# A change to a kernel

A Trainium2 kernel in raw Bass. Each change is traced through the code before it is run; then its result is given, and at the end why.

## The inputs

From the reference program:

~~~python
kernel_name = 'mk_metaformer_d4_conv_nhwc128_r4_5825f9'
~~~

The reference program's inputs, by name, type and shape:

~~~text
x: float32 [32, 16, 16, 32]
L0_conv_w_qkv: float32 [32, 384]
L0_conv_w_out: float32 [128, 32]
L0_conv_b_out: float32 [32]
L0_conv_ln_scale: float32 [32]
L0_ffn_sigma: float32 [16]
L0_ffn_phi: float32 [1024, 16]
L0_ffn_M_u: float32 [4, 3, 32, 32]
L0_ffn_M_phi_plus: float32 [4, 16, 32, 32]
L0_ffn_M_phi_minus: float32 [4, 16, 32, 32]
L0_ffn_log_weights: float32 [4]
L0_ffn_gumbel: float32 [4]
L1_conv_Wa1: float32 [32, 16]
L1_conv_ba1: float32 [16]
L1_conv_Wa2: float32 [32, 16]
L1_conv_ba2: float32 [16]
L1_conv_Wb1: float32 [32, 16]
L1_conv_bb1: float32 [16]
L1_conv_Wb2: float32 [32, 16]
L1_conv_bb2: float32 [16]
L1_conv_ln2_g: float32 [16]
L1_conv_ln2_b: float32 [16]
L1_conv_Wg: float32 [32, 32]
L1_conv_bg: float32 [32]
L1_conv_Wz: float32 [16, 32]
L1_conv_bz: float32 [32]
L1_ffn_W: float32 [32, 32]
L1_ffn_V: float32 [32, 32]
L1_ffn_gamma: float32 [32]
L1_ffn_beta: float32 [32]
L2_conv_W: float32 [9, 32, 32]
L2_ffn_gate_w: float32 [16, 32]
L2_ffn_gate_b: float32 [16]
L2_ffn_weight1: float32 [16, 33, 128]
L2_ffn_weight2: float32 [16, 129, 32]
L3_conv_W: float32 [9, 32, 32]
L3_ffn_W: float32 [32, 32]
L3_ffn_V: float32 [32, 32]
L3_ffn_gamma: float32 [32]
L3_ffn_beta: float32 [32]
~~~

## The kernel

This version passes the check below. Parts that the changes do not touch are left out, as marked.

~~~python
# ... lines 1 to 4 stand in the diff
I32 = mybir.dt.int32
ALU = mybir.AluOpType
ACT = mybir.ActivationFunctionType
AX = mybir.AxisListType.X
P = 128
B, H, W, C = 32, 16, 16, 32
T = H * W
NQ = P // C
G = B // NQ
NT = T // NQ
CH = 4
BANK = G * T // CH
QH = NT // CH
TC = T // CH
HEADS, DH = 4, 32
KF = 16
FRACS = 4
AR = 3
# ... lines 23 to 31 left out
FILT_FROM = 5
# ... lines 33 to 35 left out
PASS = T // RES
# ... lines 37 to 39 left out
HT = T // 2
FREQ = HT
TRI_ORDER = [2, 3, 0, 1]
DFT_BANKS = [6, 7, 0, 1, 2, 0, 3, 1]
FILTER_ROWS = [(at + to, rows) for at in (0, 64)
               for to, rows in ((0, slice(0, KF)), (KF, slice(64, 64 + AR)), (KF + AR, slice(KF + AR, 64)))]
QN = 6
STRIP_Q, NQ_STRIPS, R_NORMS = 2, 2, [5, 7]
BUSY_BN = (1, 0, 2)
# ... lines 49 to 56 stand in the diff
          ("rwt1", P), ("rvt1", P), ("rgam1", 1), ("rbet1", 1), ("band1", 3 * P),
# ... lines 58 to 63 stand in the diff
        def sb(name, shape, dt=F32):
            return ctx.enter_context(nc.sbuf_tensor(name, shape, dt))
        def sem(name):
            return ctx.enter_context(nc.semaphore(name))
        xQ = sb("xQ", [P, G, T])
        xR = sb("xR", [P, NT, B])
        xN = xR[:, :, :].rearrange("p (g k) c -> p g k c", g=G)
        xn = sb("xn", [P, G * T])
        xnQ = xn[:, :].rearrange("p (g t) -> p g t", g=G)
        xnH = xR[:, :, :].rearrange("p t b -> p (t b)").rearrange("p (h g w) -> p h g w", h=H, g=G)
        sq = sb("sq", [P, 2, BANK])
        lnv = sb("lnv", [P, 2, BANK])
        rs = sb("rs", [P, 2, BANK])
        attn_scratch = sb("attn_scratch", [P, 9216])
        N_W, N_FILT, N_RAW = FREQ * 2 * C, (AR + HT) * C, FRACS * C * C
        N_TOEP, N_FFT, N_PHI = (T // 2 + T // 4 + T // 8) * C, width(W_FFT), 8 * FREQ
# ... lines 80 to 86 stand in the diff
            at, cols = 0, {}
            for part, n in parts:
                cols[part] = tile[:, at:at + n]
                at += n
            return tile, cols
        consts, c_ = pack("consts", CONSTS)
        centre = c_["centre"]
        mean32 = c_["mean32"]
        ident, ones, quarter = c_["ident"], c_["ones"], c_["quarter"]
        par16 = c_["par16"]
        w_attn, c_ = pack("w_attn", W_ATTN)
        wq = c_["wq"].rearrange("p (q n) -> p q n", q=NQ)
        wk = c_["wk"].rearrange("p (q n) -> p q n", q=NQ)
        wv_t, wo_bd, bout, lnsc = c_["wv_t"], c_["wo_bd"], c_["bout"], c_["lnsc"]
        wvo = sb("wvo", [P, NQ, P])
        wm_raw = arena[:, AT_RAW:AT_RAW + N_RAW].rearrange("p (f m) -> p f m", f=FRACS)
        w_stu, c_ = pack("w_stu", W_STU)
        phi_cols = c_["phi_cols"]
        sigma, lw, gum = c_["sigma"], c_["lw"], c_["gum"]
        sig4 = sb("sig4", [P, 1])
        odd_sig4 = sb("odd_sig4", [P, 1])
        fw = sb("fw", [P, 8, FRACS])
        filt = arena[:, AT_FILT:AT_FILT + N_FILT].rearrange("p (t e) -> p t e", e=C)
        SEG_T = [T, T // 2, T // 4, T // 8]
        SEG_AT = [None, 0, T // 2, T // 2 + T // 4]
        toep = arena[:, AT_TOEP:AT_TOEP + N_TOEP].rearrange("p (t e) -> p t e", e=C)
        c_, at_ = {}, AT_FFT
# ... lines 114 to 124 stand in the diff
        x_f = attn_scratch[:, 1024:1024 + B * FREQ].rearrange("p (g n) -> p g n", g=G)
        x_fb = attn_scratch[:, 1024:1024 + B * FREQ].rearrange("p (b f) -> p f b", b=B)
        y_f = attn_scratch[:, 5120:5120 + 2 * C * B].rearrange("p (r e b) -> p r e b", r=2, b=B)
        x_tok = attn_scratch[:, 7168:7168 + G * T].rearrange("p (g h n) -> p g h n", g=G, h=2)
        r_stu = attn_scratch[:, 1024:1024 + 2 * BANK].rearrange("p (j n) -> p j n", j=2)
        tst = sb("tst", [P, 4, CH * 16])
        w_late, c_ = pack("w_late", W_LATE)
        wa, wb, wg, bg, g2, bz = (c_[n] for n in ("wa", "wb", "wg", "bg", "g2", "bz"))
        ab_bias = c_["ab_bias"].rearrange("p (k n) -> p k n", k=2)
        wz = c_["wz"].rearrange("p (j o) -> p j o", j=8)
        wz_rows, b2 = c_["wz_rows"][0:CT, :], c_["b2"][0:CT, :]
        bz2 = sb("bz2", [P, 1])
        rwt, rvt, rgam, rbet, band = ([c_[f"{n}{i}"] for i in range(2)]
                                      for n in ("rwt", "rvt", "rgam", "rbet", "band"))
        band = [b.rearrange("p (k n) -> p k n", k=3) for b in band]
        gwc, gb, w2b = c_["gwc"], c_["gb"], c_["w2b"][0:C, :]
        w1 = arena[:, 24000:24000 + E // 2 * HID].rearrange("p (e h) -> p e h", e=E // 2)
        w2 = arena[:, 26048:26048 + E * C].rearrange("p (e o) -> p e o", e=E)
        unsettled = sb("unsettled", [1, 2], I32)
        block = ctx.enter_context(nc.Block())
        s = {}
        def S(name):
            if name not in s:
                s[name] = sem(name)
            return s[name]
# ... lines 150 to 189 left out
        def ln_centre_r(pe, i, src):
            q = i - ln_at(norm_of(i))
            for r in range(NQ):
                last = pe.matmul(bank[C * r:C * r + C, q, :], centre[:, C * q:C * q + C], src[:, :, r:T:NQ],
# ... lines 194 to 208 left out
        def centre_images(pe, k, j):
            for q in range(STRIP_Q):
                for r in range(NQ):
                    last = pe.matmul(bank[C * r:C * r + C, q, 2 * TC * j:2 * TC * j + 2 * TC],
                                     centre[:, C * q:C * q + C], xQ[:, 2 * j:2 * j + 2, r:T:NQ], start=True, stop=True)
# ... lines 214 to 226 left out
        def copy_strips(dve, src):
            for q in range(STRIP_Q, NQ):
                for r in range(NQ):
                    last = dve.tensor_copy(by_batch(strips[C * r:C * r + C, q - STRIP_Q, :]),
                                           src[C * q:C * q + C, :, r:T:NQ])
                last.then_inc(S("strips"), 1)
        def centre_tok(pe, j):
            for g in (2 * j, 2 * j + 1):
                for h in range(2):
                    at_ = 2 * (g % 2) + h
                    last = pe.matmul(bank[:, j, at_ * P:at_ * P + P], xQ[:, g, HT * h:HT * h + HT], centre,
# ... lines 238 to 245 left out
        def ln_apply_r(dve, q, i):
            dve.tensor_tensor(xn[:, :].rearrange("p (n q g) -> p q g n", g=G, q=NQ)[:, q], by_batch(bank[:, q, :]),
                              by_batch(rs[:, i % 2, :]), ALU.mult).then_inc(S("ln_applied"), 1)
# ... lines 249 to 253 left out
        def ln_rstd(act, i):
# ... lines 255 to 262 left out
            act.activation(rs[:, i % 2, :], lnv[:, i % 2, :], ACT.Exp, scale=-0.5).then_inc(S("ln_rstd"), 1)
# ... lines 264 to 269 left out
        def ln_dve(dve, k, apply=None):
            for j in range(CH):
                i = ln_at(k) + j
                dve.wait_ge(S("ln_rstd"), i + 1)
                if apply is None:
                    dve.tensor_tensor(flat(xn, j), bank[:, j, :], rs[:, i % 2, :], ALU.mult)\
# ... lines 276 to 299 left out
        U = CH * NQ
        XM_END = 12288
        at[:] = [0, arena]
        a_bd = cut(64 * 8 * 16).rearrange("p (m g i) -> p m g i", m=64, g=8)
        ab_pre = cut(2048)
        xm = cut(G * T)
# ... lines 306 to 321 left out
        z_ = cut(G * T).rearrange("p (h r n g) -> p h r n g", h=2, r=RES, g=HALF)
# ... lines 323 to 338 left out
        hid = cut(E * B).rearrange("p (two e b) -> p two e b", two=2, b=B)
        moT = cut(E * B)
        moB = cut(4 * C).rearrange("p (j o) -> p j o", o=C)
        assert at[0] + 1024 <= XM_END - G * T
        moD = cut(4 * 256).rearrange("p (j m o) -> p j m o", j=4, m=8)
        ln_src = {0: lambda j: chunkQ(xQ, j), LN_RNN: lambda j: grid_cols(xQf, j)}
        def filter_turn(i, part):
            n = 2 * (i - FILT_FROM) + part
            return [n] if 0 <= n < C // 2 else []
        def back(j, q, r):
# ... lines 349 to 352 left out
        def state_sum(i, r):
            at_r = [a[:, :, r:T:RES].rearrange("p (h g) n -> p h g n", h=2) for a in ([xsQ, xnQ][i], xQ)]
# ... lines 355 to 372 left out
        def load_x(engine, half, qs):
            gs = slice(G // 2 * half, G // 2 * half + G // 2)
            for q in qs:
                engine.dma_start(xN[C * q:C * q + C, gs, :, :],
                                 x.rearrange("(g q) (h v) w c -> q (h v w) g c", q=NQ, v=1)
                                 [q].rearrange("(r k) g c -> r g k c", k=8)[:, gs]).then_inc(S(f"x_in{half}"), 16)
        @block.sync
        def _(sp):
            def load(name, dst, src):
                sp.dma_start(dst, src).then_inc(S(name), 16)
            load_x(sp, 0, (0, 1))
            load("consts_in", consts[:, :], d["consts"])
            load_x(sp, 1, (0, 1))
            load("w_attn_in", w_attn[:, :], d["w_attn"])
            for to, rows in FILTER_ROWS:
# ... lines 388 to 394 stand in the diff
            for n in (3, 2, 1):
                for r in range(NQ):
                    sp.dma_start(toep[C * r:C * r + C, SEG_AT[n]:SEG_AT[n] + SEG_T[n], :],
                                 filt[C * n:C * n + C, AR - r:AR - r + SEG_T[n], :]).then_inc(S(f"toep{n}_in"), 16)
            sp.wait_ge(S("back_f"), 2)
            for par in range(2):
                load("w_moe", w1[64 * par:64 * par + C + 1, :, :],
                     d["w1"].rearrange("(e two) d h -> two d e h", two=2)[par])
            load("w_moe", w2[:, :, :], d["w2"][:, 0:HID, :].rearrange("e h o -> h e o"))
# ... lines 404 to 408 left out
        def _(pool):
            n = [0]
            def link(ins):
                n[0] += 1
                ins.then_inc(S("pool_step"), 1)
                pool.wait_ge(S("pool_step"), n[0])
            link(pool.memset(wvo[:, :, :], 0.0))
            pool.sem_inc(S("wvo_zero"), 1)
            link(pool.memset(filt[:, 0:AR, :], 0.0))
            pool.sem_inc(S("filt_zero"), 1)
            def q_normalise(u):
                pool.wait_ge(S("q_weight"), u + 1)
# ... lines 421 to 434 stand in the diff
                    pool.wait_ge(S("wm_scaled"), u + 2)
                    m = wm_raw[:, u + 1, :]
                    link(pool.tensor_tensor(m, m, wm_raw[:, u, :], ALU.add))
                if u == FRACS - 2:
                    pool.sem_inc(S("wm_seg"), 1)
            pool.wait_ge(S("stu_ps"), 2)
            for par in range(2):
                link(pool.memset(b_s[:, par::2, W * (1 - par):W * (1 - par) + W], 0.0))
            pool.sem_inc(S("b_zero"), 1)
            def add_states(i):
# ... lines 445 to 452 left out
                pool.sem_inc(S("x_rnn0"), 1)
# ... lines 454 to 456 left out
            pool.sem_inc(S("edges"), 1)
            def guess(i):
# ... lines 459 to 461 left out
                pool.sem_inc(S("y_guess"), 1)
# ... lines 463 to 467 left out
        def _(pe):
# ... lines 469 to 471 left out
            def keep_busy(n, k, cols=BANK):
                for _ in range(n):
                    full(bank[:, k, 0:cols], ident, consts[:, 0:cols])
            pe.wait_ge(S("wvo_zero"), 1)
            for _ in range(BUSY_START):
# ... lines 477 to 486 left out
            centre_x(3)
            def filters(m):
                if m == 0:
                    pe.wait_ge(S("phi_cols"), 1)
                    pe.wait_ge(S("wm_seg"), 1)
                    pe.wait_ge(S("phi_f"), 1)
                else:
                    pe.wait_ge(S("filt_sb"), m)
                two = [slice(64 * half, 64 * half + 64) for half in range(2)]
# ... lines 496 to 502 stand in the diff
                                    wm_raw.rearrange("p f (d e) -> p f d e", e=C)[two[half], 0, :, C // 2 * half + m],
# ... lines 504 to 509 stand in the diff
                mm(bank[:, 4, :], phi_t[:, 1, :], f_near, start=False, stop=True)
                full(bank[:, 5, :], phi_t[:, 0, :], f_near).then_inc(S("phi_f_ps"), 1)
            pe.wait_ge(S("w_attn_in"), 16)
            full(bank[:, 1, 0:P], wv_t, wo_bd).then_inc(S("wvo_ps"), 1)
            def attn_proj(u):
                j, q = divmod(u, NQ)
                pe.wait_ge(S("ln_applied"), j + 1)
                if u >= 1:
                    pe.wait_ge(S("k_exp"), u)
# ... lines 519 to 537 left out
            def attn_mid(u):
                pe.wait_ge(S("k_exp"), u + 1)
                if u == 0:
                    pe.wait_ge(S("ln_logged"), CH)
                if u >= 1:
                    pe.wait_ge(S("k_rows"), u)
                for i in range(4):
                    last = pe.transpose(bank[:, 3, i * P:(i + 1) * P], kE[:, u % 2, i * P:(i + 1) * P], ident)
                last.then_inc(S("k_tr"), 1)
            def attn_ctx(u):
# ... lines 548 to 551 left out
                for g in range(2):
                    for half in range(2):
                        for h in range(HEADS):
                            cols = slice((2 * g + half) * P + C * h, (2 * g + half) * P + C * h + C)
                            last = mm(bank[C * h:C * h + C, 6, g * C:(g + 1) * C], kN[:, u % 2, cols], vo[:, u % 2, cols],
                                      start=(half == 0), stop=(half == 1))
                last.then_inc(S("ctx_ps"), 1)
            def attn_out(j):
# ... lines 560 to 562 left out
                    pe.wait_ge(S("attn_y"), j)
                for g in range(2):
                    for q in range(NQ):
                        u = NQ * j + q
                        last = full(bank[C * q:C * q + C, 7, g * T:(g + 1) * T], cwt[:, u % (2 * NQ), g, :],
                                    qn[:, u % QN, g * T:(g + 1) * T])
                last.then_inc(S("attn_ps"), 1)
            def centre_y(j):
                pe.wait_ge(S("attn_y"), j + 1)
                ln_centre(pe, CH + j, flat(yb, j))
            for i in range(U + 3):
                if i < U:
                    attn_proj(i)
                if i == FILT_FROM - 1:
                    filter_spectra()
                if 0 <= i - 1 < U:
                    attn_mid(i - 1)
                if i < U:
                    attn_q_v(i)
                if 0 <= i - 2 < U:
                    attn_ctx(i - 2)
                if U - 4 < i <= U:
                    pe.wait_ge(S("filt_sb"), C // 2)
                    keep_busy(BUSY_DRAIN, 4)
                if i >= 3 and (i - 3) % NQ == NQ - 1:
                    attn_out((i - 3) // NQ)
                for m in filter_turn(i, 1):
                    filters(m)
                if i == U:
                    centre_y(0)
                if i == U + 1:
# ... lines 594 to 603 left out
            def transform(g):
# ... lines 605 to 609 left out
                for q in range(NQ):
                    for k in range(4):
                        last = full(bank[C * k:C * k + C, DFT_BANKS[g], FREQ * q:FREQ * q + FREQ],
                                    x_tok[:, g, k // 2, C * q:C * q + C], f_tok[:, k % 2, :])
# ... lines 614 to 652 left out
            for n in range(FREQ // NQ):
                for k in range(NQ):
                    f = FREQ // NQ * k + n
# ... lines 656 to 661 left out
            for g in range(G):
                for r in range(2):
                    for q in range(NQ):
                        last = mm(bank[C * q:C * q + C, 4 + g // 4, (g % 4) * HT:(g % 4) * HT + HT],
                                  y_f[:, r, :, NQ * g + q], f_back[:, r, :], start=(r == 0), stop=(r == 1))
                if g % 4 == 3:
                    last.then_inc(S("back_f"), 1)
            def rows_to_columns(j):
                pe.wait_ge(S("stu_rows"), j + 1)
                for r in range(NQ):
                    for q in range(NQ):
                        last = full(bank[C * q:C * q + C, j, r * P:(r + 1) * P], ident[:, C * r:C * r + C],
# ... lines 674 to 729 left out
            for m in range(8):
                pe.wait_ge(S("z_cols_sb"), m // 4 + 1)
                last = pe.transpose(bank[:, 4 + m // 4, (m % 4) * P:(m % 4 + 1) * P], z_cols[:, m * P:(m + 1) * P], ident)
# ... lines 733 to 737 left out
            for m in range(8):
                last = pe.transpose(bank[:, 6 + m // 4, (m % 4) * P:(m % 4 + 1) * P], zn[:, m * P:(m + 1) * P],
                                    ident)
# ... lines 741 to 766 left out
            def rnn(i, k):
# ... lines 768 to 778 left out
                def drive(s, h):
                    mm(place(s, h), ident, z_[:, h, s % RES, :, :], start=True, stop=False)
# ... lines 781 to 796 left out
                full(bank[0:1, 0, 0:1], moved[:, 1:2], ones[:, 0:1]).then_inc(S("settled_sum"), 1)
# ... lines 798 to 801 left out
                with pe.If(by_steps != 0):
                    with pe.Fori(0, PASS) as n8:
                        for r in range(RES):
                            mm(bank[:, 6 + r % 2, 0:G], ident, z_[:, :, r, bass.ds(n8, 1), :], start=True, stop=False)
# ... lines 806 to 808 left out
                    if i == 1:
                        pe.wait_ge(S("y_step1"), T + 1)
                        for r in range(RES):
                            if r >= 1:
                                pe.wait_ge(S("rows_again"), r)
                            for g in range(G):
                                to = bank[0:PASS, 4 + g // HALF, (g % HALF) * P:(g % HALF + 1) * P]
                                mm(to, y_[:, g // HALF, r, 1:PASS + 1, g % HALF], ident, start=True, stop=False)
                                last = mm(to, xQ[:, g, r:T:RES], ident, start=False, stop=True)
# ... lines 818 to 820 left out
            def scan(i, k):
# ... lines 822 to 829 left out
                def rows_back(j, rs_):
                    for r in rs_:
                        for q in range(NQ):
                            last = full(bank[C * q:C * q + C, j, r * P:(r + 1) * P], ident[:, C * r:C * r + C],
# ... lines 834 to 839 left out
                for h in range(1, H):
# ... lines 841 to 845 left out
                    j, turn = h // 4 - 1, h % 4
                    if j >= 0 and turn < 2:
                        rows_back(j, (2 * turn, 2 * turn + 1))
                    elif j >= 0 and turn == 3:
# ... lines 850 to 867 left out
            def experts():
                pe.wait_ge(S("ln_applied"), ln_at(7))
                for j in range(4):
                    for gg in range(2):
                        last = full(bank[64 * gg:64 * gg + 64, 4 + j // 2, (j % 2) * T:(j % 2 + 1) * T],
# ... lines 873 to 876 left out
                for g in range(G):
                    for h in range(2):
                        m = 2 * g + h
                        last = pe.transpose(bank[:, m // 4, (m % 4) * P:(m % 4 + 1) * P],
                                            xmQ[:, g, h * P:(h + 1) * P], ident)
                last.then_inc(S("xtok_ps"), 1)
                keep_busy(BUSY_EXPERTS[0], 7)
                for half in range(2):
                    for j in (2 * half, 2 * half + 1):
                        pe.wait_ge(S("pm"), j + 1)
                        for h in range(2):
                            m = 2 * j + h
                            last = pe.transpose(bank[:, 6 + half, (m % 4) * P:(m % 4 + 1) * P],
                                                pm[:, j, h * P:(h + 1) * P], ident)
# ... lines 891 to 893 left out
                    pe.wait_ge(S("pmt"), half + 1)
                    for g in range(4 * half, 4 * half + 4):
# ... lines 896 to 902 left out
                for e in range(E):
                    half = slice(64 * (e % 2), 64 * (e % 2) + C + 1)
                    last = full(bank[:, 2 + e % 2, e // 2 * B:(e // 2 + 1) * B], w1[half, e // 2, :],
                                pool_[half, e // 2, :])
# ... lines 907 to 912 left out
                for g in range(G):
                    pe.wait_ge(S("eo_bd"), g // 4 + 1)
                    last = full(bank[:, 4 + g // 2, (g % 2) * T:(g % 2 + 1) * T],
# ... lines 916 to 927 left out
        def _(act):
            n = [0]
            def link(ins):
                n[0] += 1
                ins.then_inc(S("act_step"), 1)
                act.wait_ge(S("act_step"), n[0])
            def lnexp():
                act.preload_act_table_set("natural_log_exp_and_others")
            def filter_setup():
# ... lines 937 to 940 left out
                link(act.activation(sig4[:, :], sigma, ACT.Ln))
                link(act.activation(sig4[:, :], sig4[:, :], ACT.Exp, scale=0.25))
                for at, sign in ((0, 1.0), (32, -1.0), (64, 1.0), (96, -1.0)):
                    last = act.activation(odd_sig4[at:at + 32, :], sig4[at:at + 32, :], ACT.Copy, scale=sign)
                last.then_inc(S("sig4"), 1)
            for half in range(2):
                load_x(act, half, (2, 3))
# ... lines 948 to 956 left out
            for q in range(NQ):
                rows = slice(C * q, C * q + C)
                last = act.activation(wvo[rows, q, :], bank[rows, 1, 0:P], ACT.Copy, scale=DH ** -0.5 / T)
            last.then_inc(S("wvo"), 1)
            ln_rstd(act, 2)
            def a_k(u):
# ... lines 963 to 965 left out
                for g in range(2):
                    last = act.activation(kE[:, u % 2, g * T:(g + 1) * T], bank[:, 0, g * T:(g + 1) * T], ACT.Exp,
# ... lines 968 to 970 left out
            def a_v(u):
# ... lines 972 to 974 left out
                act.activation(vo[:, u % 2, :], bank[:, 1, :], ACT.Copy).then_inc(S("v_sb"), 1)
# ... lines 976 to 980 left out
            def a_kn(u):
# ... lines 982 to 984 left out
                act.activation(kN[:, u % 2, :], bank[:, 3, :], ACT.Copy).then_inc(S("k_rows"), 1)
# ... lines 986 to 988 left out
            def a_filters(m):
                act.wait_ge(S("filt_ps"), m + 1)
                act.activation(filt[:, AR:, m::C // 2].rearrange("p t e -> p e t"), bank[:, 4:6, 2 * FREQ:2 * FREQ + HT],
                               ACT.Copy)
                act.activation(w_f[:, m::C // 2, :], bank[:, 4:6, 0:2 * FREQ], ACT.Copy).then_inc(S("filt_sb"), 1)
            for i in range(U + 3):
                if i in (2, 3):
                    act.wait_ge(S("w_spec_in"), 16 * len(FILTER_ROWS))
                    act.wait_ge(S("fw_done"), 1)
                    for n_ in (2 * i - 4, 2 * i - 3):
                        act.activation(wm_raw[:, n_, :], wm_raw[:, n_, :], ACT.Copy, scale=fw[:, 7, n_:n_ + 1])\
                            .then_inc(S("wm_scaled"), 1)
                if 0 <= i - 1 < U:
                    a_q(i - 1)
                    a_kn(i - 1)
# ... lines 1004 to 1011 stand in the diff
                if i == 0:
                    ln_rstd(act, 3)
                if i < U:
                    a_v(i)
                if i == 0:
                    filter_setup()
                for m in filter_turn(i, 1):
                    a_filters(m)
                if i == U + 1:
# ... lines 1021 to 1030 left out
            def tok_rstd(j):
                act.wait_ge(S("tok_sum"), j + 1)
                js = slice(16 * j, 16 * j + 16)
                link(act.activation(tst[:, 1, js], tst[:, 0, js], ACT.Ln, bias=LN_TOK, scale=1.0 / C))
                act.activation(tst[:, 2, js], tst[:, 1, js], ACT.Exp, scale=-0.5).then_inc(S("tok_rstd"), 1)
            def keep_spectrum(g):
                act.wait_ge(S("x_f_ps"), g + 1)
                act.activation(x_f[:, g, :], bank[:, DFT_BANKS[g], :], ACT.Copy).then_inc(S("x_f_act"), 1)
# ... lines 1039 to 1056 left out
            def keep_rows(j):
                act.wait_ge(S("stu_ps"), j + 1)
                act.activation(r_stu[:, j, :], bank[:, 6 + j, :], ACT.Copy).then_inc(S("stu_rows"), 1)
# ... lines 1060 to 1075 left out
            def blocks_of_a(gs):
                for g in gs:
                    ins = act.activation(a_bd[:, :, g, :], a_s.rearrange("p (m i) -> p m i", i=16), ACT.Copy,
                                         scale=par16[:, g:g + 1])
# ... lines 1080 to 1092 left out
            for k in range(2):
                act.wait_ge(S("z_cols"), k + 1)
                act.activation(flat(z_cols, k), bank[:, 4 + k, :], ACT.Copy).then_inc(S("z_cols_sb"), 1)
# ... lines 1096 to 1098 left out
            link(act.activation(zst[:, 2, :], zst[:, 1, :], ACT.Ln, bias=LN_TOK, scale=1.0 / CT))
            act.activation(zst[:, 3, :], zst[:, 2, :], ACT.Exp, scale=-0.5).then_inc(S("z_rstd"), 1)
            act.wait_ge(S("z_tr"), 1)
            act.activation(zT[:, :], bank[:, 6:8, :], ACT.Copy).then_inc(S("z_t"), 1)
            ln_act(act, LN_RNN)
            def rnn(i, k):
                act.wait_ge(S("bn_var"), i + 1)
                link(act.activation(rst[:, 5:6], bank[:, 5, 0:1], ACT.Ln, bias=LN_TOK))
                act.activation(rst[:, 6:7], rst[:, 5:6], ACT.Exp, scale=-0.5).then_inc(S("bn_rstd"), 1)
# ... lines 1108 to 1120 left out
                with act.If(by_steps != 0):
                    act.wait_ge(S("x_early"), RES * (i + 1))
                    act.sem_inc(S(f"y_step{i}"), 1)
# ... lines 1124 to 1129 left out
                    act.wait_ge(S(f"y_step{i}"), T + 1)
                    if i == 1:
                        act.wait_ge(S("stored"), 16 * NQ)
                        for r in range(RES):
                            act.wait_ge(S("sums_again"), r + 1)
                            for h in range(2):
                                for q in range(NQ):
                                    last = act.activation(
                                        xN[C * q:C * q + C, HALF * h:HALF * h + HALF, r, :],
                                        bank[0:PASS, 4 + h, :].rearrange("p (g m) -> p g m", g=HALF)[:, :, C * q:C * q + C],
                                        ACT.Copy)
# ... lines 1141 to 1145 left out
                act.sem_inc(S("y_final"), 1)
# ... lines 1147 to 1154 left out
            def expert_exp(j):
                act.wait_ge(S("moe_max"), j // 2 + 1)
                act.activation(ex[:, j, :], bank[:, 4 + j // 2, (j % 2) * T:(j % 2 + 1) * T], ACT.Exp,
                               bias=mo[:, 52 + j:53 + j], accum_out=mo[:, 4 + j:5 + j]).then_inc(S("moe_exp"), 1)
            def expert_share(j):
                act.wait_ge(S("moe_exp"), j + 1)
                act.wait_ge(S("moe_sum"), j + 1)
                act.activation(ex[:, j, :], ex[:, j, :], ACT.Copy, scale=mo[:, 8 + j:9 + j]).then_inc(S("moe_share"), 1)
# ... lines 1163 to 1171 left out
            act.activation(xtok.rearrange("p g h n -> p (g h n)"), bank[:, 0:4, :].rearrange("p k n -> p (k n)"), ACT.Copy).then_inc(S("xtok"), 1)
            act.wait_ge(S("pmt_ps"), 1)
            act.activation(pmt[:, 0:2].rearrange("p j h n -> p (j h n)"), bank[:, 6, :], ACT.Copy).then_inc(S("pmt"), 1)
            act.preload_act_table_set("gelu_and_others")
            act.wait_ge(S("pool_ps"), 1)
            for q in range(2):
                for par in range(2):
                    last = act.activation(pooled_to(q, par), pooled_of(q, par), ACT.Copy)
            last.then_inc(S("pooled"), 1)
            act.wait_ge(S("hid_ps"), 1)
            act.activation(hid.rearrange("p two e b -> p two (e b)"), bank[:, 2:4, 0:E // 2 * B], ACT.Gelu)\
# ... lines 1183 to 1189 left out
        def _(dve):
            n = [0]
            def link(ins):
                n[0] += 1
                ins.then_inc(S("dve_step"), 1)
                dve.wait_ge(S("dve_step"), n[0])
# ... lines 1196 to 1201 left out
            def apply_x(j):
                dve.wait_ge(S("ln_rstd"), j + 1)
                dve.tensor_tensor(flat(xn, j), bank[:, centre_bank(j), :], rs[:, j % 2, :], ALU.mult)\
                    .then_inc(S("ln_applied"), 1)
            def fraction_logits():
                dve.wait_ge(S("w_stu_in"), 16 * len(FILTER_ROWS))
                link(dve.tensor_tensor(fw[:, 0, :], lw, gum, ALU.add))
                dve.tensor_reduce(out=fw[:, 2, 0:1], in_=fw[:, 0, :], axis=AX, op=ALU.max, negate=True)\
                    .then_inc(S("fw_z"), 1)
            def fraction_weights():
                dve.wait_ge(S("fw_exp"), 1)
                link(dve.reciprocal(fw[:, 2, 2:3], fw[:, 2, 1:2]))
                link(dve.tensor_scalar(fw[:, 3, :], fw[:, 1, :], fw[:, 2, 2:3], None, ALU.mult))
                link(dve.tensor_reduce(out=fw[:, 2, 3:4], in_=fw[:, 3, :], axis=AX, op=ALU.max))
                link(dve.tensor_scalar(fw[:, 4, :], fw[:, 3, :], fw[:, 2, 3:4], None, ALU.is_equal))
                link(dve.memset(fw[:, 5, :], 0.0))
                for f in range(1, FRACS):
# ... lines 1219 to 1223 left out
            def v_k(u):
                dve.wait_ge(S("k_ps"), u + 1)
                dve.tensor_reduce(out=nkm[:, 2 * u:2 * u + 2],
                                  in_=bank[:, 0, :].rearrange("p (g t) -> p g t", g=2),
                                  axis=AX, op=ALU.max, negate=True).then_inc(S("k_max"), 1)
            def v_q(u):
                dve.wait_ge(S("q_ps"), u + 1)
                link(dve.tensor_reduce(out=qm[:, u % 2, :], in_=bank[:, 2, :].rearrange("p (k r) -> p k r", r=32),
                                       axis=AX, op=ALU.max, negate=True, apply_transpose=True))
# ... lines 1233 to 1237 left out
            def v_qw(u):
                dve.wait_ge(S("q_exp"), u + 1)
                link(dve.tensor_reduce(out=qz[:, u % 2, :], in_=qe[:, u % 2, :].rearrange("p (k r) -> p k r", r=32),
                                       axis=AX, op=ALU.add, apply_transpose=True))
# ... lines 1242 to 1247 left out
            def v_ctx(u):
# ... lines 1249 to 1253 left out
                dve.tensor_tensor(cwt[:, u % (2 * NQ), :, :], bank[:, 6, 0:2 * C].rearrange("p (g c) -> p g c", g=2), rz,
                                  ALU.mult).then_inc(S("ctx_sb"), 1)
            for i in range(U + 2):
                if i < U:
# ... lines 1258 to 1261 left out
                if 0 <= i - 1 < U:
                    v_qw(i - 1)
                if i < U:
# ... lines 1265 to 1270 left out
                if 0 <= i - 2 < U:
                    v_ctx(i - 2)
            def attn_apply(j, i):
                dve.tensor_tensor(flat(xn, j), bank[:, j, :], rs[:, i % 2, :], ALU.mult).then_inc(S("ln_applied"), 1)
                dve.wait_ge(S("ln_applied"), i + 1)
                dve.scalar_tensor_tensor(out=flat(xQf, j), in0=flat(xn, j), scalar=lnsc,
                                         in1=flat(xQf, j), op0=ALU.mult, op1=ALU.add).then_inc(S("x_attn"), 1)
            ln_dve(dve, 1, attn_apply)
            def tok_sum(j):
                dve.wait_ge(S("tok_squared"), j + 1)
                dve.tensor_reduce(out=tst[:, 0, 16 * j:16 * j + 16], in_=sq_t[:, j % 2, :].rearrange("p (m c) -> p m c", c=C),
                                  axis=AX, op=ALU.add).then_inc(S("tok_sum"), 1)
            def tok_apply(j):
                dve.wait_ge(S("tok_rstd"), j + 1)
                r_ = tst[:, 2, 16 * j:16 * j + 16].rearrange("p (m o) -> p m o", o=1).to_broadcast([P, 16, C])
                dve.tensor_tensor(x_tok[:, 2 * j:2 * j + 2, :, :].rearrange("p g h (q c) -> p (g h q) c", c=C),
                                  bank[:, j, :].rearrange("p (m c) -> p m c", c=C), r_, ALU.mult).then_inc(S("x_tok"), 1)
# ... lines 1288 to 1290 left out
            def rows_apply(a):
                i = ln_at(2) + a
                dve.wait_ge(S("ln_rstd"), i + 1)
                dve.tensor_tensor(xn[:, BANK * a:BANK * a + BANK].rearrange("p (n q g) -> p q g n", q=NQ, g=G),
                                  bank[:, CH + a, :].rearrange("p (q g n) -> p q g n", q=NQ, g=G),
                                  rs[:, i % 2, :].rearrange("p (q g n) -> p q g n", q=NQ, g=G), ALU.mult)\
# ... lines 1297 to 1312 left out
            for half in range(2):
                dve.wait_ge(S("back_f"), half + 1)
                late = xQ[:, 4 * half:4 * half + 4, HT:T]
                last = dve.tensor_tensor(late, bank[:, 4 + half, :].rearrange("p (g t) -> p g t", g=4), late, ALU.add)
# ... lines 1317 to 1322 left out
            def twice(j, i):
                h4 = xnH[:, 4 * j:4 * j + 4, :, :].rearrange("p h g w -> p g h w")
                for out_ in (xm.rearrange("p (w g h) -> p g h w", w=W, g=G)[:, :, 4 * j:4 * j + 4, :], h4):
                    last = dve.tensor_tensor(out_, bank[:, j, :].rearrange("p (g h w) -> p g h w", g=G, w=W),
                                             rs[:, i % 2, :].rearrange("p (g h w) -> p g h w", g=G, w=W), ALU.mult)
# ... lines 1328 to 1338 left out
            def add_ab_bias(k, half):
                dve.wait_ge(S("ab_ps"), 2 * k + (half if k else 1 - half) + 1)
                first = 4 * k + 2 * half
                return dve.tensor_tensor(pre4[:, 32 * half:32 * half + 32, :],
                                         bank[:, first:first + 2, :].rearrange("p k (m n) -> p (k m) n", n=2 * CT),
# ... lines 1344 to 1347 left out
            for k in range(2):
# ... lines 1349 to 1354 left out
                dve.tensor_tensor((b_in if k else a_in).rearrange("p (m c) -> p m c", c=CT), pre4[:, :, 0:CT], pre4[:, :, CT:2 * CT],
                                  ALU.mult).then_inc(S(["a_in", "b_in"][k]), 1)
            dve.wait_ge(S("a_s"), 1)
            for g in range(ACT_BD, 8):
                last = dve.tensor_scalar(a_bd[:, :, g, :], a_s.rearrange("p (m i) -> p m i", i=16),
                                         par16[:, g:g + 1], None, ALU.mult)
# ... lines 1361 to 1364 left out
            link(dve.tensor_reduce(out=zst[:, 0, :], in_=zp, axis=AX, op=ALU.add))
            link(dve.tensor_scalar(zst[:, 0, :], zst[:, 0, :], -1.0 / CT, None, ALU.mult))
# ... lines 1367 to 1370 left out
            dve.tensor_scalar(wz[:, :, :], wz[:, :, :], g2, None, ALU.mult).then_inc(S("wz_g"), 1)
            dve.wait_ge(S("z_sq"), 1)
            dve.tensor_reduce(out=zst[:, 1, :], in_=z4[1], axis=AX, op=ALU.add).then_inc(S("z_var"), 1)
# ... lines 1374 to 1376 left out
            dve.tensor_tensor(zn.rearrange("p (m c) -> p m c", c=CT), zc.rearrange("p (m c) -> p m c", c=CT), zr,
                              ALU.mult).then_inc(S("z_n"), 1)
            dve.wait_ge(S("gate"), 1)
            dve.wait_ge(S("bz2"), 1)
            def add_triangle(k):
                dve.wait_ge(S("tri_ps"), k + 1)
                xc = grid_cols(xQf, k)
                link(dve.scalar_tensor_tensor(out=flat(upd, k), in0=bank[:, k, :], scalar=bz2[:, :], in1=flat(gate, k),
                                              op0=ALU.add, op1=ALU.mult))
                dve.tensor_tensor(xc, xc, flat(upd, k).rearrange("p (j n) -> p n j", j=4), ALU.add)\
                    .then_inc(S("x_tri"), 1)
            def normalise_cols(k):
                n = ln_at(LN_RNN) + k
                dve.wait_ge(S("ln_rstd"), n + 1)
                dve.tensor_tensor(flat(xn, k), bank[:, k, :], rs[:, n % 2, :], ALU.mult).then_inc(S("ln_applied"), 1)
# ... lines 1392 to 1402 left out
            def rnn(i, k):
# ... lines 1404 to 1409 left out
                dve.scalar_tensor_tensor(out=rst[:, 2:3], in0=rst[:, 1:2], scalar=rst[:, 1:2], in1=mv[:, 1:2],
                                         op0=ALU.mult, op1=ALU.add).then_inc(S("bn_var_in"), 1)
                link(dve.tensor_copy(rst[:, 0:1], bank[:, 4, 0:1]))
                dve.wait_ge(S("bn_rstd"), i + 1)
                link(dve.tensor_tensor(rst[:, 7:8], rst[:, 6:7], rgam[i], ALU.mult))
                link(dve.scalar_tensor_tensor(out=rst[:, 9:10], in0=rst[:, 7:8], scalar=rst[:, 0:1], in1=rbet[i],
                                              op0=ALU.mult, op1=ALU.subtract))
                for r in range(RES):
                    for h in range(2):
# ... lines 1419 to 1424 left out
                        last = dve.tensor_scalar(z_r, wx_r, rst[:, 7:8], rst[:, 9:10], ALU.mult, ALU.subtract)
# ... lines 1426 to 1450 left out
                link(dve.tensor_reduce(out=moved[:, 0:1], in_=y_old.rearrange("p h n g -> p (h n g)"), axis=AX, op=ALU.max,
# ... lines 1452 to 1460 left out
            def scan(i, k):
# ... lines 1462 to 1475 left out
                def normalise(j):
                    n = ln_at(k + 1) + j
                    dve.wait_ge(S("ln_rstd"), n + 1)
                    dve.tensor_tensor([tokens(xmQ, j), by_batch(flat(xm, j))][i], by_batch(bank[:, j, :]),
                                      by_batch(rs[:, n % 2, :]), ALU.mult)\
# ... lines 1481 to 1497 left out
            def experts():
                for half in range(2):
                    two = slice(2 * half, 2 * half + 2)
                    dve.wait_ge(S("gate_l"), half + 1)
                    link(dve.tensor_reduce(out=mo[:, two], in_=bank[:, 4 + half, :].rearrange("p (j t) -> p j t", j=2),
                                           axis=AX, op=ALU.max, negate=True))
                    dve.scalar_tensor_tensor(out=mo[:, 52 + 2 * half:54 + 2 * half], in0=mo[:, two], scalar=gb,
# ... lines 1505 to 1539 left out
                for half in range(2):
                    js = slice(2 * half, 2 * half + 2)
                    dve.tensor_tensor(moD[:, js, :, :],
                                      moB[:, js, :].rearrange("p j (m o) -> p j m o", m=1).to_broadcast([P, 2, 8, C]),
                                      par16.rearrange("p (j m o) -> p j m o", j=1, o=1).to_broadcast([P, 2, 8, C]),
                                      ALU.mult).then_inc(S("eo_bd"), 1)
# ... lines 1546 to 1553 left out
def lay_out(x, **w):
    import numpy as np
    w = {k: np.asarray(v) for k, v in w.items()}
    f = np.float32
    def blocks(m, n=NQ):
        r, c = m.shape
        out = np.zeros((n * r, n * c), f)
# ... lines 1561 to 1563 left out
    def by_block(m):
        out = np.zeros((NQ, C, NQ, m.shape[-1]), f)
        for q in range(NQ):
            out[q, :, q] = m[q] if m.ndim == 3 else m
        return out.reshape(P, -1)
    def rows(v, n=P):
        return np.tile(v.reshape(1, -1), (n, 1))
    def column(v):
        return np.tile(v.reshape(-1, 1), (P // v.size, 1))
    def padded(m):
        return np.concatenate([m, np.zeros((P - m.shape[0], m.shape[1]), f)])
    def gather(parts, table):
        for name, n in parts:
            assert table[name].shape == (P, n), (name, table[name].shape)
        return np.ascontiguousarray(np.concatenate([table[n] for n, _ in parts], axis=1))
    eye = np.eye(P, dtype=f)
    mean = blocks(np.full((C, C), 1.0 / C, f))
    consts = {"centre": blocks(np.eye(C, dtype=f) - f(1.0 / C)), "mean32": mean, "ident": eye,
              "quarter": np.tile(np.eye(C, dtype=f) / NQ, (NQ, NQ)), "ones": np.ones((P, 1), f),
              "par16": np.kron(np.eye(8, dtype=f), np.ones((16, 1), f))}
    qkv = w["L0_conv_w_qkv"]
    attn = {"wv_t": np.tile(qkv[:, 2 * P:].T, (1, NQ)),
            "wo_bd": by_block(w["L0_conv_w_out"].reshape(HEADS, C, C)),
            "wk": by_block(qkv[:, P:2 * P]), "wq": by_block(qkv[:, 0:P]),
            "bout": column(w["L0_conv_b_out"]), "lnsc": column(w["L0_conv_ln_scale"])}
    spec = np.zeros((P, FRACS, C, C), f)
# ... lines 1590 to 1614 stand in the diff
            "wb": blocks(np.concatenate([t["Wb1"], t["Wb2"]], axis=1)), "wg": blocks(t["Wg"]),
            "ab_bias": rows(np.concatenate([t["ba1"], t["ba2"], t["bb1"], t["bb2"]])), "bg": column(t["bg"]),
            "wz": blocks(t["Wz"], 8), "wz_rows": padded(np.tile(t["Wz"], (1, NQ))), "g2": column(t["ln2_g"]),
            "b2": column(t["ln2_b"]), "bz": column(t["bz"])}
    for i, (cell, scan) in enumerate((("L1_ffn_", "L2_conv_W"), ("L3_ffn_", "L3_conv_W"))):
        band = np.zeros((NQ, C, 3, NQ, C), f)
        for p in range(NQ):
            for b in range(3):
                for r in range(NQ):
                    k = 4 * (b - 1) + p - r + 4
                    if 0 <= k < TAPS:
                        band[p, :, b, r] = w[scan][k]
        late |= {f"rwt{i}": blocks(w[cell + "W"].T), f"rvt{i}": blocks(w[cell + "V"].T),
                 f"rgam{i}": column(w[cell + "gamma"]), f"rbet{i}": column(w[cell + "beta"]),
                 f"band{i}": band.reshape(P, -1)}
# ... lines 1630 to 1636 stand in the diff
    import concourse.bacc as _bacc
    from concourse import mybir as _mybir
    from concourse.bass_utils import run_bass_kernel_spmd as _run
    nc = _bacc.Bacc("TRN2", target_bir_lowering=False, num_devices=1)
    arrays, args = {}, {}
    for name, a in lay_out(**inputs).items():
        arrays[f"in_{name}"] = _np.ascontiguousarray(a)
        args[name] = nc.dram_tensor(f"in_{name}", a.shape, _mybir.dt.from_np(a.dtype), kind="ExternalInput").ap()
    args["out"] = nc.dram_tensor("out_0", (B, H, W, C), _mybir.dt.float32, kind="ExternalOutput").ap()
# ... lines 1646 to 1648 left out
~~~

## The check

Each version is built for the chip and then run in the instruction-level simulator with its race detector on. The run must end, and the outputs must be finite and agree with the reference within bounds. A version can fail by a data race, a semaphore race, a deadlock, NaN or inf, wrong values, a read of memory that it has not written, or a refusal by the build. The simulator fills memory that was never written with NaN and refuses most reads of bytes that still belong to an earlier tile.

## Change 1, to the kernel above

~~~diff
--- before.py
+++ after.py
@@ -1,4 +1,6 @@
+import math
 from contextlib import ExitStack
+import numpy as np
 import concourse.bass as bass
 from concourse import mybir
 F32 = mybir.dt.float32
@@ -49,8 +51,8 @@
 SETTLED = 2.0 ** -20
 CONSTS = [("centre", P), ("mean32", P), ("ident", P), ("quarter", P), ("ones", 1), ("par16", 8)]
 W_ATTN = [("wv_t", P), ("wo_bd", P), ("wk", NQ * P), ("wq", NQ * P), ("bout", 1), ("lnsc", 1)]
-W_STU = [("phi_cols", HT), ("sigma", 1), ("lw", FRACS), ("gum", FRACS)]
-W_FFT = [("phi_t", 2 * P), ("altern", 1), ("f_far", 4 * FREQ), ("f_near", 4 * FREQ), ("f_tok", 2 * FREQ), ("f_back", 2 * HT)]
+W_STU = [("phi_cols", T), ("sigma", 1), ("lw", FRACS), ("gum", FRACS)]
+W_FFT = [("far", 4 * FREQ), ("near", 4 * FREQ), ("tok", 2 * FREQ), ("back", 2 * HT)]
 W_LATE = [("wa", P), ("wb", P), ("wg", P), ("ab_bias", 4 * CT), ("bg", 1), ("wz", 8 * C), ("wz_rows", P), ("g2", 1),
           ("b2", 1), ("bz", 1),
           ("rwt0", P), ("rvt0", P), ("rgam0", 1), ("rbet0", 1), ("band0", 3 * P),
@@ -58,6 +60,17 @@
           ("gwc", NQ * E), ("gb", 1), ("w2b", E)]
 def width(parts):
     return sum(n for _, n in parts)
+def fourier():
+    turn = 2.0 * math.pi * np.outer(np.arange(HT), np.arange(FREQ)) / T
+    cos, sin, flip = np.cos(turn), np.sin(turn), (-1.0) ** np.arange(HT)
+    first = np.arange(FREQ) == 0
+    inner, middle = np.where(first, 0.0, sin), np.where(first, flip[:, None], cos)
+    near = np.concatenate([cos, -inner, inner, middle], axis=1)
+    parts = {"near": near, "far": near * np.tile((-1.0) ** np.arange(FREQ), 4),
+             "tok": np.concatenate([cos, np.where(first, flip[:, None], -sin)], axis=1),
+             "back": np.concatenate([np.where(first[:, None], 1.0, 2.0) * cos.T,
+                                     np.where(first[:, None], flip, -2.0 * sin.T)], axis=1) / T}
+    return np.concatenate([parts[n] for n, _ in W_FFT], axis=1).astype(np.float32)
 def build(nc, force_steps=False, **d):
     x, out = d["x"], d["out"]
     with ExitStack() as ctx:
@@ -80,7 +93,7 @@
         AT_FILT, AT_RAW = N_W, N_W + N_FILT
         AT_TOEP = AT_RAW + N_RAW
         AT_FFT = AT_TOEP + N_TOEP
-        arena = sb("arena", [P, max(AT_FFT + N_FFT + N_PHI, 27744)])
+        arena = sb("arena", [P, max(AT_FFT + N_FFT + N_PHI + T, 26560)])
         bank = ctx.enter_context(nc.psum_tensor("bank", [P, 8, BANK], F32))
         def pack(name, parts):
             tile = sb("sb_" + name, [P, width(parts)])
@@ -114,11 +127,12 @@
         for part, n_ in W_FFT:
             c_[part] = arena[:, at_:at_ + n_]
             at_ += n_
-        phi_t = c_["phi_t"].rearrange("p (k n) -> p k n", k=2)
-        altern, f_far, f_near = c_["altern"], c_["f_far"], c_["f_near"]
-        f_tok = c_["f_tok"].rearrange("p (r f) -> p r f", r=2)
-        f_back = c_["f_back"].rearrange("p (r t) -> p r t", r=2)
+        f_far, f_near = c_["far"], c_["near"]
+        f_tok = c_["tok"].rearrange("p (r f) -> p r f", r=2)
+        f_back = c_["back"].rearrange("p (r t) -> p r t", r=2)
         phi_f = arena[:, at_:at_ + N_PHI]
+        phi_t = arena[:, at_ + N_PHI:at_ + N_PHI + T].rearrange("p (k n) -> p k n", k=2)
+        w_fft = nc.inline_tensor(fourier(), "fourier").ap()
         w_f = arena[:, 0:N_W].rearrange("p (e n) -> p e n", e=C)
         w_fr = arena[:, 0:N_W].rearrange("p (e r f) -> p f r e", e=C, r=2)
         sq_t = attn_scratch[:, 0:2 * BANK].rearrange("p (k n) -> p k n", k=2)
@@ -388,7 +402,7 @@
                 load("w_stu_in", w_stu[to:to + rows.stop - rows.start, :], d["w_stu"][rows, :])
             for to, rows in FILTER_ROWS:
                 load("w_spec_in", wm_raw[to:to + rows.stop - rows.start, :, :].rearrange("p f m -> p (f m)"), d["w_spec"][rows, :])
-            load("w_fft_in", arena[:, AT_FFT:AT_FFT + N_FFT], d["w_fft"])
+            load("w_fft_in", arena[:, AT_FFT:AT_FFT + N_FFT], w_fft)
             load("w_late_in", w_late[:, :], d["w_late"])
             sp.wait_ge(S("filt_zero"), 1)
             sp.wait_ge(S("filt_sb"), C // 2)
@@ -421,14 +435,9 @@
                 link(pool.tensor_tensor(qn[:, u % QN, :], qe[:, u % 2, :], qn[:, u % QN, :], ALU.mult))
                 pool.sem_inc(S("q_norm"), 1)
             pool.wait_ge(S("sig4"), 1)
-            link(pool.tensor_scalar(phi_cols[:, 0:HT:2], phi_cols[:, 0:HT:2], sig4[:, :], None, ALU.mult))
-            link(pool.tensor_scalar(phi_cols[:, 1:HT:2], phi_cols[:, 1:HT:2], odd_sig4[:, :], None, ALU.mult))
+            link(pool.tensor_scalar(phi_cols[:, 0:T:2], phi_cols[:, 0:T:2], sig4[:, :], None, ALU.mult))
+            link(pool.tensor_scalar(phi_cols[:, 1:T:2], phi_cols[:, 1:T:2], odd_sig4[:, :], None, ALU.mult))
             pool.sem_inc(S("phi_cols"), 1)
-            pool.wait_ge(S("w_fft_in"), 16)
-            for two in range(2):
-                minus = phi_t[:, :, 64 * two + 32:64 * two + 32 + KF]
-                link(pool.tensor_scalar(minus, minus, altern, None, ALU.mult))
-            pool.sem_inc(S("phi_t"), 1)
             for u in range(U):
                 q_normalise(u)
                 if u < FRACS - 1:
@@ -496,7 +505,7 @@
                 for half in range(2):
                     full(bank[:, 4 + half, 2 * FREQ:2 * FREQ + HT],
                          wm_raw.rearrange("p f (d e) -> p (f d) e", e=C)[two[half], :, C // 2 * half + m],
-                         phi_cols[two[half], :])
+                         phi_cols[two[half], 0:HT])
                 for k in range(4):
                     for half in range(2):
                         last = full(bank[C * k:C * k + C, 4 + half, 0:2 * FREQ],
@@ -504,6 +513,10 @@
                                     phi_f[two[half], 2 * FREQ * k:2 * FREQ * k + 2 * FREQ])
                 last.then_inc(S("filt_ps"), 1)
             def filter_spectra():
+                pe.wait_ge(S("phi_cols"), 1)
+                for k in range(2):
+                    last = pe.transpose(bank[:, 4, k * HT:(k + 1) * HT], phi_cols[:, k * HT:(k + 1) * HT], ident)
+                last.then_inc(S("phi_t_ps"), 1)
                 pe.wait_ge(S("w_fft_in"), 16)
                 pe.wait_ge(S("phi_t"), 1)
                 mm(bank[:, 4, :], phi_t[:, 0, :], f_far, start=True, stop=False)
@@ -1004,8 +1017,10 @@
                 if i < U:
                     a_k(i)
                 if i == FILT_FROM - 1:
+                    act.wait_ge(S("phi_t_ps"), 1)
+                    act.activation(phi_t, bank[:, 4, 0:T].rearrange("p (k n) -> p k n", k=2), ACT.Copy).then_inc(S("phi_t"), 1)
                     act.wait_ge(S("phi_f_ps"), 1)
-                    act.activation(phi_f, bank[:, 4:6, :].rearrange("p k n -> p (k n)"), ACT.Copy, scale=sig4[:, :])\
+                    act.activation(phi_f, bank[:, 4:6, :].rearrange("p k n -> p (k n)"), ACT.Copy)\
                         .then_inc(S("phi_f"), 1)
                 for m in filter_turn(i, 0):
                     a_filters(m)
@@ -1590,25 +1605,11 @@
     spec[0:KF] = w["L0_ffn_M_phi_plus"].transpose(1, 0, 2, 3)
     spec[32:32 + KF] = w["L0_ffn_M_phi_minus"].transpose(1, 0, 2, 3)
     spec[64:64 + AR] = w["L0_ffn_M_u"].transpose(1, 0, 2, 3)
-    phi, sigma = np.zeros((P, HT), f), np.ones((P, 1), f)
-    phi_t = np.zeros((T, 2, 64), f)
+    phi, sigma = np.zeros((P, T), f), np.ones((P, 1), f)
     for k in (0, 32):
-        phi[k:k + KF] = w["L0_ffn_phi"][0:HT].T
+        phi[k:k + KF] = w["L0_ffn_phi"][0:T].T
         sigma[k:k + KF, 0] = w["L0_ffn_sigma"]
-        phi_t[:, :, k:k + KF] = w["L0_ffn_phi"][0:T, None, :]
     phi[64:64 + AR, 0:AR] = np.eye(AR, dtype=f)
-    phi_t[0:AR, :, KF:KF + AR] = np.eye(AR, dtype=f)[:, None, :]
-    turn = 2.0 * np.pi * np.outer(np.arange(HT), np.arange(FREQ)) / T
-    cos, sin, flip = np.cos(turn), np.sin(turn), (-1.0) ** np.arange(HT)
-    top = np.where(np.arange(FREQ) == 0, 0.0, 1.0)
-    middle = np.where(np.arange(FREQ) == 0, flip[:, None], cos)
-    near = np.concatenate([cos, -sin * top, sin * top, middle], axis=1)
-    far = near * np.tile((-1.0) ** np.arange(FREQ), 4)
-    tok = np.concatenate([cos, np.where(np.arange(FREQ) == 0, flip[:, None], -sin)], axis=1)
-    back = np.stack([np.where(top[:, None] > 0, 2.0, 1.0) * cos.T, np.where(top[:, None] > 0, -2.0 * sin.T, flip)], axis=1) / T
-    fft = {"phi_t": phi_t.reshape(2, HT, P).transpose(1, 0, 2).reshape(HT, 2 * P), "altern": flip[:, None].astype(f),
-           "f_far": far.astype(f), "f_near": near.astype(f), "f_tok": tok.astype(f),
-           "f_back": back.reshape(FREQ, 2 * HT).astype(f)}
     stu = {"phi_cols": phi, "sigma": sigma, "lw": rows(w["L0_ffn_log_weights"]), "gum": rows(w["L0_ffn_gumbel"])}
     t = {k[len("L1_conv_"):]: v for k, v in w.items() if k.startswith("L1_conv_")}
     late = {"wa": blocks(np.concatenate([t["Wa1"], t["Wa2"]], axis=1)),
@@ -1630,7 +1631,7 @@
     late |= {"gwc": blocks(w["L2_ffn_gate_w"].T), "gb": column(w["L2_ffn_gate_b"]),
              "w2b": padded(w["L2_ffn_weight2"][:, HID, :].T)}
     return {"x": np.asarray(x), "consts": gather(CONSTS, consts), "w_attn": gather(W_ATTN, attn),
-            "w_stu": gather(W_STU, stu), "w_fft": gather(W_FFT, fft), "w_spec": spec.reshape(P, -1), "w_late": gather(W_LATE, late),
+            "w_stu": gather(W_STU, stu), "w_spec": spec.reshape(P, -1), "w_late": gather(W_LATE, late),
             "w1": w["L2_ffn_weight1"], "w2": w["L2_ffn_weight2"]}
 def kernel(**inputs):
     import numpy as _np
~~~

### Trace

1. The hunks in order.
- Imports: `math` and a module-level `np`.
- Tables: `phi_cols` grows from HT to T columns. `W_FFT` loses `phi_t` and `altern`, and its parts are renamed far, near, tok, back.
- New `fourier()` builds a [128, 1536] table on the host.
- Arena: the size becomes max(AT_FFT + N_FFT + N_PHI + T, 26560).
- Views: `phi_t` moves behind `phi_f`, and `w_fft` is an inline tensor.
- SP: `w_fft_in` loads from that tensor.
- Pool: `phi_cols` is scaled over T columns. The wait on `w_fft_in`, the two `minus` multiplies and the `phi_t` increment go.
- PE filters: reads `phi_cols[..., 0:HT]`.
- PE `filter_spectra`: waits `phi_cols`, makes two transposes into bank 4, increments `phi_t_ps`.
- ACT at i = 4: waits `phi_t_ps`, copies bank 4 to `phi_t`, increments `phi_t`. The `phi_f` copy loses its `scale=sig4`.
- `lay_out`: phi has T columns, and the FFT tables and the `w_fft` input go.

2. Host table. `turn` is [128, 128]. `first` marks column 0. `near` is cos, -inner, inner, middle, 4·128 = 512 columns. The old `-sin * top`, `sin * top` and `middle` give the same values. `far` multiplies by the same alternating row. `tok` and `back` have 256 columns each, and `back` places its two parts side by side, as the old stack and reshape did. The concatenation follows `W_FFT`, so the order agrees with the views. The width is 512 + 512 + 256 + 256 = 1536 = `width(W_FFT)`. This closes at `for n, _ in W_FFT`.

3. Arena extents. N_W = 8192, N_FILT = 131·32 = 4192, N_RAW = 4096 and N_TOEP = 224·32 = 7168, so AT_FFT = 23648. The tables end at 25184, `phi_f` ends at 26208 and `phi_t` at 26464. `w1` starts at 24000. The gate output `bank[64 * gg:64 * gg + 64` holds NQ·E rows, so E = 16. HID is 128, since the output of the matmul with `w1` fills `bank[:, ...]`, so `w1` ends at 25024. `w2` runs from 26048 to 26048 + 16·32 = 26560, which is the constant in the max. Do the printed views fit 26560 columns? They do. Some `cut` lines are left out, so their extents cannot be summed. The arena shrinks by 1184 columns and `w_stu` grows by 128, so total space falls.

4. Reuse of the arena by `w1` and `w2`. SP waits `sp.wait_ge(S("back_f"), 2)` first. PE increments that after its `f_back` reads, which come after its reads of `phi_t` and `phi_f`. ACT's write of `phi_t` would precede PE's read through semaphore `phi_t`. Closed by the `back_f` wait.

5. Scaling. Transposing `phi_cols` gives a [t, p] layout. The loads in `FILTER_ROWS` put plus phi at at+0..15, the identity at at+16..18 and minus phi at at+32..47, for at = 0 and 64. This matches the old `phi_t` with its two copies of 64. Pool multiplies even columns by `sig4` and odd columns by `odd_sig4`, whose sign is -1 on partitions 32..63 and 96..127. That reproduces `altern` on the minus columns, and column 128 + t has the parity of t. The sigma factor formerly applied by `scale=sig4[:, :]` is already inside `phi_t`, and the identity rows carry sigma 1. The values agree.

6. Legality of the new operands. The transposes read SBUF [128, 128] fp32 with `ident` and write 2·128 columns of fp32, 1 KiB of one 2 KiB bank. The next user of bank 4 is `mm(bank[:, 4, :], ..., start=True`, which per the Trainium skill's PSUM page clears the written bits and overwrites. ACT reads PSUM and writes fp32 SBUF, which that page allows. Does the transpose reach bank 4 earlier than the old matmul might? The old `phi_t` increment followed Pool's `phi_cols` increment in the same stream, with only the table load's arrival and the `minus` steps between. Neither orders a reader of bank 4, so the new wait loses no such ordering.

7. Semaphores of the new handshake. `phi_cols` gets one increment, and two PE places wait for 1. `phi_t_ps` gets one increment and one wait. `phi_t` now has ACT as its only printed incrementer. The counts suffice on paper. The remaining question is whether ACT can reach its part while PE is held in `filter_spectra`.

8. PE trips. At i = 0 PE runs `attn_proj(0)` and `attn_q_v(0)`, with no mid. At i = 1 it runs `attn_proj(1)`, `attn_mid(0)`, `attn_q_v(1)`. At i = 3 it runs `attn_proj(3)`, `attn_mid(2)`, `attn_q_v(3)`, `attn_ctx(1)`. So `k_tr` stands at 3 after trip 3. At i = 4 PE runs `attn_proj(4)`, which waits `k_exp` >= 4, then `filter_spectra()`, and only then `attn_mid(3)`, whose `last.then_inc(S("k_tr"), 1)` makes the fourth increment. Inside `filter_spectra` PE transposes, increments `phi_t_ps` to 1 and stops at `pe.wait_ge(S("phi_t"), 1)`.

9. ACT trips. At i = 3 ACT runs `a_q(2)`, `a_kn(2)`, `a_k(3)`, `a_v(3)`. `a_k(3)` brings `k_exp` to 4, so PE passes `attn_proj(4)`. At i = 4 the order is `a_q(3)`, `a_kn(3)`, then `a_k(4)`, and after these `if i == FILT_FROM - 1:` with `act.wait_ge(S("phi_t_ps"), 1)` and the `phi_t` copy. Is `a_kn(3)` able to finish? Its body copies bank 3 into `kN[:, 1, :]`, and bank 3 is what `attn_mid(3)` fills. The lines between its `def` and the copy (982 to 984) are left out. `k_tr` is the signal that those transposes are complete, and kN for unit 3 has no other source, so the copy must be held until `k_tr` reaches 4.

10. The cycle. PE waits for `phi_t` >= 1, which ACT raises only after `a_kn(3)`. ACT in `a_kn(3)` needs the fourth `k_tr`, which PE raises only in `attn_mid(3)`, after `filter_spectra`. Could another increment meet either? Pool's `pool.sem_inc(S("phi_t"), 1)` is deleted, and `attn_mid` runs once per trip. Each engine has its own instruction stream, so a blocked wait holds everything behind it.

11. Comparison with the old order. Formerly `phi_t` came from Pool ahead of its `for u in range(U)` loop, independent of ACT's trip 4. PE passed `filter_spectra`, ran `attn_mid(3)`, and ACT reached `phi_f_ps` afterwards. That wait on ACT was one-way at this point, since PE needs `phi_f` only in `filters(0)` at i = 5. The new handshake makes PE wait in both directions within trip 4.

12. Remaining place: `nc.inline_tensor(fourier(), "fourier").ap()` gives a [128, 1536] fp32 source for a destination of equal shape. The Trainium skill does not say anything about this call, and no printed line contradicts it.

13. Weighing. The values, extents and reuse of memory close. The ACT copy placed behind `a_kn(3)`, against a PE wait placed ahead of `attn_mid(3)`, forms a cycle on every schedule and is met before any output. The one unseen piece is the wait inside `a_kn`, which the data dependency on bank 3 requires. The forecast is that PE and ACT stop for ever in trip 4.

Verdict before the run: it deadlocks (chance of passing: 4 in 100).

### Result

The version deadlocked.

~~~text
DeadlockException: Deadlock detected!
simulate(): machine quiescent with 19 timeline(s) still parked — deadlock:
  Core 0: PE waits for ACT, ACT waits for PE.
  The program has branches, so an instruction said to be still to come may never run.
  Core 0: PE is stuck at I-379 (Matmult, kernel.py:522): phi_t (Sem154) is 0 and must be >= 1. ACT I-3209 (Activation, kernel.py:1021) would add 1, but comes 5 instructions after I-3202, where ACT is stuck.
  Core 0: ACT is stuck at I-3202 (EventSemaphore, just before kernel.py:998): k_tr (Sem147) is 3 and must be >= 4. PE I-387 (Matmult, kernel.py:558) would add 1, but comes 7 instructions after I-379, where PE is stuck; 12 more instructions would add to it.
  Core 0: DVE is stuck at I-4362 (TensorReduce, kernel.py:1246): q_ps (Sem144) is 4 and must be >= 5. PE I-389 (Matmult, kernel.py:480) would add 1, but comes 8 instructions after I-379, where PE is stuck; 11 more instructions would add to it.
  Core 0: PL is stuck at I-139 (TensorTensor, kernel.py:435): q_weight (Sem122) is 4 and must be >= 5. DVE I-4379 (StreamTrans
~~~

## Trying a fix

Step 10 found this cycle: PE I-379 lacks `phi_t` (0 of 1), while ACT I-3202, in `a_kn(3)`, lacks the fourth `k_tr`. The repair moves ACT's wait and copy ahead of `a_kn(3)`, after `a_q(3)`, which the message shows finishing. Its last line is cut.

~~~diff
--- before.py
+++ after.py
@@ -1014,10 +1014,11 @@
                 if 0 <= i - 1 < U:
                     a_q(i - 1)
+                    if i == FILT_FROM - 1:
+                        act.wait_ge(S("phi_t_ps"), 1)
+                        act.activation(phi_t, bank[:, 4, 0:T].rearrange("p (k n) -> p k n", k=2), ACT.Copy).then_inc(S("phi_t"), 1)
                     a_kn(i - 1)
                 if i < U:
                     a_k(i)
                 if i == FILT_FROM - 1:
-                    act.wait_ge(S("phi_t_ps"), 1)
-                    act.activation(phi_t, bank[:, 4, 0:T].rearrange("p (k n) -> p k n", k=2), ACT.Copy).then_inc(S("phi_t"), 1)
                     act.wait_ge(S("phi_f_ps"), 1)
                     act.activation(phi_f, bank[:, 4:6, :].rearrange("p k n -> p (k n)"), ACT.Copy)\
~~~

PE reached its `phi_t` wait while ACT had issued nothing past `a_q(3)`, so `phi_t_ps` can arrive at the new place. The copy then frees PE to reach `attn_mid(3)` and raise `k_tr` to 4. Counts and storage stay the same, and `phi_f_ps` remains a one-way wait. The remaining risk is a fault hidden later, in the new table, the smaller arena or bank 4. Passing is likely. Chance of passing: 87 in 100.

The patched version passed the check.

The pass confirms that the patch cures the fault on the simulator; the patched version was not run on a chip. The patch keeps all of the change's parts, and only ACT's wait and copy move. What it gives up is freedom in ACT's trip 4: `a_kn(3)` and `a_k(4)` now stand behind the transposes and the copy. The wait for `phi_f_ps` needs no such move, since PE raises `phi_f_ps` before `attn_mid(3)` and waits for `phi_f` only in `filters(0)`, in trip 5.

## Why change 1 failed

The deciding rule comes from the code and the message: an engine held at a wait cannot reach the increment that the other engine needs. Before change 1 Pool raised `phi_t` without needing ACT's trip 4, and that protected these lines.

A chip would hang too: the same waits stand in the same instruction streams, and the Trainium skill's page on debugging hangs lists unsatisfiable semaphore waits as a cause of hangs.

The trace in hindsight. The forecast before the run was right. Steps 8 to 10 decided it. Step 9 rested on left-out lines for the wait inside `a_kn`; the message settles that doubt. Step 3 infers E and HID from bank shapes and leaves the `cut` extents open. Step 6 calls the `mm` the next user of bank 4, but ACT's copy into `phi_t` reads that bank first. Step 11 says that PE needs `phi_f` only in `filters(0)`, but every `filters(m)` reads it, and only the wait stands in `filters(0)` alone. Neither slip touches the cycle. Steps 6 and 12 leave bank 4's earlier readers and the inline tensor unproved by printed lines; the patched version's pass on the simulator supports both there.

To carry over. When a producer moves to another engine's stream, list the waits ahead of its increment in that stream, and check that none needs, directly or through other engines, an increment the consumer issues only after its own wait.
